# A change to a kernel

A Trainium2 kernel in raw Bass. Each change is traced through the code before it is run; then its result is given, and at the end why.

## The inputs

From the reference program:

~~~python
kernel_name = 'mk_flamingo_gated_d2_seqx_r2_8d3599'
~~~

The reference program's inputs, by name, type and shape:

~~~text
x: float32 [8, 512, 512]
ctx_1024: float32 [8, 77, 512]
g_xattn: float32 [2]
g_ffn: float32 [2]
L0_xattn_Wq: float32 [512, 512]
L0_xattn_bq: float32 [512]
L0_xattn_Wk: float32 [512, 512]
L0_xattn_bk: float32 [512]
L0_xattn_Wv: float32 [512, 512]
L0_xattn_bv: float32 [512]
L0_xattn_Wo: float32 [512, 512]
L0_xattn_bo: float32 [512]
L0_ffn_router_w: float32 [512, 8]
L0_ffn_router_b: float32 [8]
L0_ffn_routed_w1: float32 [8, 512, 256]
L0_ffn_routed_w3: float32 [8, 512, 256]
L0_ffn_routed_w2: float32 [8, 256, 512]
L0_ffn_shared_w1: float32 [2, 512, 256]
L0_ffn_shared_w3: float32 [2, 512, 256]
L0_ffn_shared_w2: float32 [2, 256, 512]
L1_ffn_w1: float32 [2048, 512]
L1_ffn_conv_w: float32 [2048, 1, 3]
L1_ffn_conv_b: float32 [2048]
L1_ffn_w2: float32 [512, 2048]
~~~

## The kernel

This version passes the check below. Parts that the changes do not touch are left out, as marked.

~~~python
from contextlib import ExitStack
import concourse.bass as bass
from concourse import mybir
F32 = mybir.dt.float32
FR = mybir.dt.float32r
BF16 = mybir.dt.bfloat16
I32 = mybir.dt.int32
U32 = mybir.dt.uint32
ALU = mybir.AluOpType
ACT = mybir.ActivationFunctionType
AX = mybir.AxisListType
ds = bass.ds
# ... lines 13 to 19 left out
def flamingo(nc, x, ctx, ctxT, gates, wqT, wkT, wvT, woT, bq, bk, bv, bo, router_w, router_b,
             w13, w2e, w1T, conv_w, conv_b, w2T, out):
    B, C, D = ctx.shape
    T = x.shape[0]
    S = T // B
    KD = D // P
    NT = T // P
    TB = S // P
    HD = 32
    H = D // HD
    HG = P // HD
    NG = H // HG
    CP = C + C % 2
    E = router_w.shape[2]
# ... lines 34 to 51 left out
    def tile_rows(t, first, n=1):
        if n == 1:
            return t[ds(first * P, P), :]
        return t[ds(first * P, n * P), :].rearrange("(n p) d -> p n d", p=P)
    with ExitStack() as top:
        def keep(name, shape, dt):
            return top.enter_context(nc.sbuf_tensor(name, shape, dt))
# ... lines 59 to 68 left out
        n.C = C
# ... lines 70 to 86 left out
        n.S = S
        n.SCALE = SCALE
        n.T = T
        n.TB = TB
# ... lines 91 to 141 left out
def attention(nc, n):
    B, C, D, S, KD, NT, TB, HD, H, HG, NG, E = n.B, n.C, n.D, n.S, n.KD, n.NT, n.TB, n.HD, n.H, n.HG, n.NG, n.E
# ... lines 144 to 146 left out
    GC = HG * C
    with ExitStack() as ctx:
        def sb(name, shape, dt, c=ctx):
            return c.enter_context(nc.sbuf_tensor(name, shape, dt))
        def sem(name, c=ctx):
            return c.enter_context(nc.semaphore(name))
        wq = sb("wq", [P, 2, KD, D], FR)
        wo = sb("wo", [P, 2, KD, D], FR)
        kc = sb("k_all", [P, B, NG, C], F32)
        vc = sb("v_all", [C, B, D], F32)
        kbd = sb("k_blocks", [P, 2, NG, GC], FR)
        vbd = sb("v_blocks", [C, 2, H, P], FR)
# ... lines 159 to 164 left out
        with ExitStack() as c1:
            wraw = sb("wraw", [P, 4, KD, D], F32, c1)
            wkv = sb("wkv", [P, 2, 2, KD, D], FR, c1)
            craw = sb("craw", [P, KD, B * C], F32, c1)
            cts = sb("cts", [P, 2, KD, B * C], FR, c1)
            bk_s = sb("bk_s", [P, NG], F32, c1)
            bv_s = sb("bv_s", [C, D], F32, c1)
# ... lines 172 to 190 left out
            def _(sp):
                sp.dma_start(craw[:], n.ctxT).then_inc(ctx_in, 16)
                for i, w in enumerate((n.wkT, n.wvT, n.wqT, n.woT)):
# ... lines 194 to 196 left out
                sp.dma_start(bv_s[:], n.bv.partition_broadcast(C)).then_inc(small_in, 16)
# ... lines 198 to 219 left out
            def _(dve):
# ... lines 221 to 228 left out
                for half_b in range(2):
                    for m in range(NG):
                        dve.wait_ge(kv_full, use + 1)
                        bs = slice(half_b * B // 2, (half_b + 1) * B // 2)
                        dve.tensor_scalar(kc[:, bs, m, :],
                                          kv_ps[use % 4][:, 0:B // 2 * C].rearrange("p (b c) -> p b c", c=C),
                                          bk_s[:, m:m + 1], None, ALU.add).then_inc(kv_free, 1)
                        use += 1
                for b in range(B):
                    dve.wait_ge(kv_full, use + 1)
                    dve.tensor_tensor(vc[:, b], kv_ps[use % 4][0:C, :], bv_s[:], ALU.add).then_inc(kv_free, 1)
# ... lines 240 to 243 left out
                dve.tensor_scalar(bo_t[:], bo_s[:], tg[:, 0:1], None, ALU.mult)
            @block.tensor
            def _(pe):
                use = 0
                pe.wait_ge(lo_done, 2)
                N = B // 2 * C
# ... lines 250 to 262 left out
                for bb in range(B):
                    pe.wait_ge(kv_free, use - 3)
                    for k in range(KD):
                        for pa, pb in PASSES:
                            mm = pe.matmul(kv_ps[use % 4][0:C, :], cts[:, pa, k, bb * C:(bb + 1) * C],
# ... lines 268 to 276 left out
        prob = sb("prob", [P, 2, H, C], F32)
        pT = sb("pT", [C, 2, H, W2], FR)
        oT = sb("oT", [P, 2, NG, W2], FR)
        xres = sb("xres", [P, 2, D], F32)
        x1 = sb("x1", [P, 2, D], F32)
# ... lines 282 to 294 left out
        s_ps = ctx.enter_context(nc.psum_tensor("s_ps", [P, NG, 512], F32))
# ... lines 296 to 299 left out
        mv1_done = sem("mv1_done")
        mv2_done = sem("mv2_done")
        st_done = sem("st_done")
        rs_tmp = sem("rs_tmp")
        rs1_done = sem("rs1_done")
        rs2_done = sem("rs2_done")
        xn_done = sem("xn_done")
# ... lines 307 to 313 left out
        s_full = sem("s_full")
# ... lines 315 to 337 left out
        def before(s, first, front, back):
            if isinstance(s, int):
                return max(0, min(s + 1, NSTEP)) * front + max(0, s) * first + max(0, s - 1) * back
            return s * (front + first + back) + (front - back)
# ... lines 342 to 347 left out
        def plan(mid, back, front):
            t = (["x0", "x1"] if front else []) + ([("p", 0, g) for g in range(NG)] if mid else []) \
                + (["n0", "n1"] if back else []) + ([("p", 1, g) for g in range(NG)] if mid else [])
            m = (["o0", "o1", "w0", "w1"] if back else []) + (["q0", "q1"] if front else []) \
                + (["r0", "r1"] if back else [])
            return {u: i for i, u in enumerate(t)}, {u: i for i, u in enumerate(m)}
# ... lines 354 to 362 left out
        def _(sp):
            def run(s, b, mid, back, front, par=None):
                par = s % 2 if par is None else par
                if front:
                    if not (isinstance(s, int) and s < 0):
                        sp.wait_ge(xn_done, (s + 1) * 2)
                    sp.dma_start(xin[:], tile_rows2(n.x, s + 1)).then_inc(x_in, 16)
                if back:
                    sp.dma_start(xres[:], tile_rows2(n.x, s - 1)).then_inc(xres_in, 16)
                    for j in range(2):
                        sp.wait_ge(m_free, m_base(s) + plan(mid, back, front)[1][f"w{j}"] + 1)
                        sp.dma_start(n.tile_rows(n.x1_d, (s - 1) * 2 + j), x1[:, j]).then_inc(x1_out, 16)
# ... lines 375 to 383 left out
        def _(pool):
            def rstd(mv_sem, count, mv, ve, rs, out_sem, tmp_count):
                pool.wait_ge(mv_sem, count)
                pool.tensor_tensor(ve[:], mv[:, :, 1], eps[:], ALU.add).then_inc(rs_tmp, 1)
                pool.wait_ge(rs_tmp, tmp_count)
                pool.tensor_tensor(rs[:], ve[:], half[:], ALU.pow).then_inc(out_sem, 1)
            def run(s, b, mid, back, front, par=None):
                par = s % 2 if par is None else par
                tmp = before(s, 0, 1, 1)
                if front:
                    rstd(mv1_done, s * 2 + 4, mv1, ve1, rs1, rs1_done, tmp + 1)
# ... lines 395 to 398 left out
                if mid:
                    normalise(s, 0)
                if back:
                    rstd(mv2_done, s * 2, mv2, ve2, rs2, rs2_done, tmp + (2 if front else 1))
                if mid:
                    normalise(s, 1)
            def normalise(s, j):
                pool.wait_ge(ri_done, s * 2 + j + 1)
                pool.tensor_tensor(prob[:, j], prob[:, j], ri[:, j].unsqueeze(2).to_broadcast([P, H, C]),
                                   ALU.mult).then_inc(p_done, 1)
            whole(pool, run)
        @block.scalar
        def _(act):
# ... lines 412 to 414 left out
            def run(s, b, mid, back, front, par=None):
                par = s % 2 if par is None else par
                tb, mb = t_base(s), m_base(s)
                t, m = plan(mid, back, front)
                def keys(b):
                    for i in range(HG):
                        q = slice(i * HD, (i + 1) * HD)
                        act.activation(kbd[q, 0, :, i * C:(i + 1) * C], kc_heads(q, b),
# ... lines 423 to 432 left out
                if mid:
                    exps(0)
                if back:
                    for i, u in enumerate(("o0", "o1")):
# ... lines 437 to 439 left out
                if mid and par == 0:
# ... lines 441 to 445 left out
                if mid:
                    exps(1)
                    for g in range(NG):
                        tcopy(("p", 0, g), pT[:, 0, g * HG:(g + 1) * HG, 0:P], C)
# ... lines 450 to 458 left out
                if mid:
                    for g in range(NG):
                        tcopy(("p", 1, g), pT[:, 0, g * HG:(g + 1) * HG, P:W2], C)
            whole(act, run)
        @block.vector
        def _(dve):
            def run(s, b, mid, back, front, par=None):
                par = s % 2 if par is None else par
                tb, mb = t_base(s), m_base(s)
                t, m = plan(mid, back, front)
                hb = before(s, 0, 4, 2)
                sb0 = before(s, 0, 2, 2)
                def keys(b):
                    for i in range(HG):
                        q = slice(i * HD, (i + 1) * HD)
                        dve.wait_ge(bd_hi, b * 2 * HG + i + 1)
                        hi = kbd[q, 0, :, i * C:(i + 1) * C].bitcast(F32)
                        dve.tensor_tensor(kbd[q, 1, :, i * C:(i + 1) * C],
# ... lines 477 to 484 left out
                def softmax_in(j):
                    for pair in range(2):
                        dve.wait_ge(s_full, s * 4 + 2 * j + pair + 1)
                        hs = slice(pair * H // 2, (pair + 1) * H // 2)
                        sc = s_ps[:, 2 * pair:2 * pair + 2, 0:GC].rearrange("p g (i c) -> p g i c", c=C)
                        mxp = mx[:, j, hs].rearrange("p (g i) -> p g i", i=HG)
                        dve.tensor_reduce(mxp, sc, AX.X, ALU.max).then_inc(mx_done, 1)
                        dve.wait_ge(mx_done, s * 4 + 2 * j + pair + 1)
                        dve.tensor_tensor(prob[:, j, hs].rearrange("p (g i) c -> p g i c", i=HG), sc,
                                          mxp.unsqueeze(3).to_broadcast([P, 2, HG, C]), ALU.subtract).then_inc(s_sub, 1)
                def softmax_sum(j):
                    dve.wait_ge(e_done, s * 4 + 2 * j + 2)
                    dve.tensor_reduce(sm[:, j], prob[:, j], AX.X, ALU.add).then_inc(sum_done, 1)
                    dve.wait_ge(sum_done, s * 2 + j + 1)
                    dve.reciprocal(ri[:, j], sm[:, j]).then_inc(ri_done, 1)
                def norm_stats(src_of, st, mv, done, base):
                    for j in range(2):
                        dve.bn_stats(st[:, j], src_of(j)).then_inc(st_done, 1)
                    for j in range(2):
                        hold(dve, st_done, base + j + 1, n.passed_dve)
                        dve.bn_aggr(mv[:, j], st[:, j]).then_inc(done, 1)
                if front:
                    dve.wait_ge(x_in, s * 16 + 32)
                    norm_stats(lambda j: xin[:, j], st1, mv1, mv1_done, sb0)
                if mid:
                    softmax_in(0)
                if front:
                    dve.wait_ge(rs1_done, s + 2)
                    for j in range(2):
                        dve.tensor_scalar(xn[:, j], xin[:, j], mv1[:, j, 0:1], rs1[:, j:j + 1], ALU.subtract,
                                          ALU.mult).then_inc(xn_done, 1)
                if back:
                    for i, u in enumerate(("o0", "o1")):
# ... lines 518 to 520 left out
                if mid and par == 0:
# ... lines 522 to 525 left out
                if mid:
# ... lines 527 to 531 left out
                if back:
# ... lines 533 to 535 left out
                    for j in range(2):
                        u = f"w{j}"
                        dve.wait_ge(m_full, mb + m[u] + 1)
                        dve.scalar_tensor_tensor(out=x1[:, j], in0=m_ps[:, m[u] % 2], scalar=tg[:, 0:1], in1=xres[:, j],
                                                 op0=ALU.mult, op1=ALU.add).then_inc(m_free, 1)
                    dve.wait_ge(m_free, mb + m["w1"] + 1)
                    norm_stats(lambda j: x1[:, j], st2, mv2, mv2_done, sb0 + (2 if front else 0))
                if mid:
                    for g in range(NG):
                        hs = slice(g * HG, (g + 1) * HG)
                        tlow(("p", 0, g), pT[:, 1, hs, 0:P], pT[:, 0, hs, 0:P], C)
# ... lines 547 to 550 left out
                if back:
                    dve.wait_ge(rs2_done, s)
                    if not (isinstance(s, int) and s <= 1):
                        dve.wait_ge(xn2_out, (s - 1) * 32)
                    for j in range(2):
                        dve.tensor_scalar(xn2[:, j], x1[:, j], mv2[:, j, 0:1], rs2[:, j:j + 1], ALU.subtract,
                                          ALU.mult).then_inc(xn2_done, 1)
# ... lines 558 to 578 left out
                if mid:
                    for g in range(NG):
                        hs = slice(g * HG, (g + 1) * HG)
                        tlow(("p", 1, g), pT[:, 1, hs, P:W2], pT[:, 0, hs, P:W2], C)
            whole(dve, run)
        @block.tensor
        def _(pe):
            def run(s, b, mid, back, front, par=None):
                par = s % 2 if par is None else par
                tb, mb = t_base(s), m_base(s)
                t, m = plan(mid, back, front)
# ... lines 590 to 595 left out
                def scores(j):
                    for g in range(NG):
                        if g % 2 == 0 and not (isinstance(s, int) and s * 4 + 2 * j + g // 2 < 2):
                            pe.wait_ge(s_sub, s * 4 + 2 * j + g // 2 - 1)
                        for pa, pb in PASSES:
                            mm = pe.matmul(s_ps[:, g, 0:GC], qT[:, par, pa, g, j * P:(j + 1) * P], kbd[:, pb, g, :],
                                           start=((pa, pb) == PASSES[0]), stop=((pa, pb) == PASSES[-1]))
                        if g % 2:
                            mm.then_inc(s_full, 1)
                def prob_transposes(j):
                    pe.wait_ge(p_done, s * 2 + j + 1)
                    for g in range(NG):
                        t_room(("p", j, g))
                        for i in range(HG):
                            mm = pe.transpose(t_ps[0:C, t[("p", j, g)] % 2, i * P:(i + 1) * P], prob[:, j, g * HG + i, :],
                                              ident[:])
                        mm.then_inc(t_full, 1)
                if mid:
# ... lines 614 to 630 left out
                if mid:
                    scores(1)
                if front:
                    pe.wait_ge(xn_done, s * 2 + 4)
# ... lines 635 to 650 left out
                if mid:
                    prob_transposes(0)
                if front:
                    pe.wait_ge(t_free, tb + t["x1"] + 1)
# ... lines 655 to 680 left out
                if mid:
                    prob_transposes(1)
            whole(pe, run)
def experts(nc, n):
    NT, E, KD, D, KH, HID, NSH, NE = n.NT, n.E, n.KD, n.D, n.KH, n.HID, n.NSH, n.NE
# ... lines 686 to 695 left out
    with ExitStack() as ctx:
        def sb(name, shape, dt):
            return ctx.enter_context(nc.sbuf_tensor("e_" + name, shape, dt))
        def sem(name):
            return ctx.enter_context(nc.semaphore("e_" + name))
        def psum(name, shape, dt=F32):
            return ctx.enter_context(nc.psum_tensor("e_" + name, shape, dt))
# ... lines 703 to 709 left out
        before = sb("before", [P, P], BF16)
# ... lines 711 to 715 left out
        tiles = sb("tiles", [P, E], F32)
        tcum = sb("tcum", [P, E], F32)
        first = sb("first", [P, E + 1], F32)
# ... lines 719 to 745 left out
        s_ps = psum("s_ps", [P, 512])
# ... lines 747 to 983 left out
        def _(dve):
# ... lines 985 to 1005 left out
            for e in range(E):
                ins = dve.tensor_tensor_scan(cum[:, e], onesf[:], tot[:, e], 0.0, ALU.mult, ALU.add)
# ... lines 1008 to 1010 left out
            then(dve.tensor_reduce(tiles[:], big[:], AX.X, ALU.add))
            then(dve.tensor_scalar(tiles[:], tiles[:], float(MT), None, ALU.max))
            then(dve.tensor_tensor_scan(tcum[:], onesf[:, 0:E], tiles[:], 0.0, ALU.mult, ALU.add))
            dve.tensor_tensor(first[:, 0:E], tcum[:], tiles[:], ALU.subtract)
            then(dve.tensor_copy(first[:, E:E + 1], tcum[:, E - 1:E]))
            dve.tensor_tensor(bounds[:], first[:], least[:], ALU.subtract).then_inc(bounds_done, 1)
            then(dve.tensor_tensor(base[:], cum[:], tot[:], ALU.subtract))
            then(dve.scalar_tensor_tensor(out=base[:], in0=first[:, 0:E].unsqueeze(2).to_broadcast([P, E, NT]),
                                          scalar=float(P), in1=base[:], op0=ALU.mult, op1=ALU.add))
            then(dve.tensor_tensor(pos[:], r_ps[:, 0].rearrange("p (t e) -> p t e", e=E),
                                   base[:].rearrange("p e t -> p t e"), ALU.add))
            for s in range(2):
                ins = dve.tensor_tensor(sel[:, s], hot[:, s], pos[:], ALU.mult)
            then(ins)
            then(dve.tensor_reduce(posf[:], sel[:], AX.X, ALU.add))
# ... lines 1026 to 1029 left out
            then(dve.tensor_scalar(gate[:, 0], den[:], tg[:, 2:3], None, ALU.mult))
            then(dve.tensor_tensor(gate[:, 1], gate[:, 0], ex[:], ALU.mult))
# ... lines 1032 to 1034 left out
            def shared(t, lead=True, last=False):
                for i in range(NSH):
                    dve.wait_ge(sg_done, t * NSH + i + 1)
                    dve.tensor_tensor(hh[:, i], u_ps[:, i, HID:2 * HID], sg[:, i], ALU.mult).then_inc(hh_done, 1)
# ... lines 1039 to 1047 left out
            def add_shared(t):
# ... lines 1049 to 1052 left out
                dve.scalar_tensor_tensor(out=x2[:], in0=y_ps[:], scalar=tg[:, 2:3], in1=xr[:], op0=ALU.mult,
                                         op1=ALU.add).then_inc(x2_done, 1)
            def routed(r, last):
                g = r + NT
                dve.wait_ge(sg_done, g + NT * (NSH - 1) + 1)
                dve.tensor_tensor(hh[:, 0], u_ps[:, 0, HID:2 * HID], sg[:, 0], ALU.mult).then_inc(hh_done, 1)
# ... lines 1059 to 1063 left out
            def quantise(c):
# ... lines 1065 to 1067 left out
                dve.tensor_scalar(raw, raw, inv[:, i:i + 1], MAGIC, ALU.mult, ALU.add).then_inc(fq_steps, 1)
# ... lines 1069 to 1082 left out
            dve.tensor_reduce(inv[:], s_ps[:, 0:2 * NC].rearrange("p (i c) -> p i c", c=NC), AX.X, ALU.add).then_inc(mean_steps, 1)
            dve.wait_ge(mean_steps, 1)
            dve.tensor_scalar(mean[:], inv[:], 1.0 / (D * DH), EPS_Q, ALU.mult, ALU.max).then_inc(mean_steps, 1)
# ... lines 1086 to 1102 left out
        def _(pe):
            pe.wait_ge(consts, 1)
            pe.wait_ge(chosen_done, 1)
            for i, m in enumerate((before, ones)):
# ... lines 1107 to 1121 left out
            def down(g, pars):
                pe.wait_ge(h_lo, g + 1)
                for i, par in enumerate(pars):
# ... lines 1125 to 1160 left out
            pe.matmul(s_ps[:, 0:2 * NC], fones[:], asum[:].rearrange("p i c -> p (i c)"), start=True,
# ... lines 1162 to 1193 left out
def fuse(nc, n):
    B, C, D, KD, NT, TB = n.B, n.C, n.D, n.KD, n.NT, n.TB
    ident, tg, gate, slot = n.ident, n.tg, n.gate, n.slot
    with ExitStack() as ctx:
        def sb(name, shape, dt=F32):
            return ctx.enter_context(nc.sbuf_tensor(name, shape, dt))
        def sem(name):
            return ctx.enter_context(nc.semaphore(name))
        def psum(name, shape):
            return ctx.enter_context(nc.psum_tensor(name, shape, F32))
        x1 = sb("f_x1", [P, 2, TB, D])
# ... lines 1205 to 1209 left out
        craw = sb("f_craw", [C, 2, D])
        ctraw = sb("f_ctraw", [P, 2, KD, C])
        xn = sb("f_xn", [P, TB, D])
        xT = sb("f_xT", [P, TB, KD, P])
        pr = sb("pr", [P, TB, C])
        prT = sb("prT", [C, TB, P])
        x3 = sb("x3", [P, TB, D])
# ... lines 1217 to 1219 left out
        mv = sb("f_mv", [P, 2, TB, 2])
        ve = sb("f_ve", [P, 2, TB])
        rs = sb("f_rs", [P, 2, TB])
        nmr = sb("nmr", [P, 2, TB])
        nm = sb("nm", [P, TB])
# ... lines 1225 to 1234 left out
        s_ps = psum("f_s_ps", [P, TB, P])
# ... lines 1236 to 1244 left out
        comb = sem("comb")
        st_done = sem("f_st_done")
        mv1_done = sem("f_mv1_done")
        mv2_done = sem("f_mv2_done")
        ve_done = sem("f_ve_done")
        rs1_done = sem("f_rs1_done")
        rs2_done = sem("f_rs2_done")
        nmr1_done = sem("nmr1_done")
        nmr2_done = sem("nmr2_done")
        xn_done = sem("f_xn_done")
        t_full = sem("f_t_full")
        t_copied = sem("f_t_copied")
        s_full = sem("f_s_full")
        nm_done = sem("nm_done")
        e_done = sem("f_e_done")
        p_full = sem("p_full")
        p_copied = sem("p_copied")
        ri_done = sem("f_ri_done")
        rt_done = sem("rt_done")
        o_full = sem("o_full")
        x3_done = sem("x3_done")
        x4_done = sem("x4_done")
        am_done = sem("am_done")
        amc_done = sem("amc_done")
        ami_done = sem("ami_done")
        sc_done = sem("sc_done")
        q_done = sem("q_done")
        xd_done = sem("xd_done")
        x3_out = sem("x3_out")
        xd_out = sem("xd_out")
        def steps(eng, run, straight=3):
            run(-1, False, False, True, 1)
            run(0, False, True, True, 0)
            last = B // 2 - straight // 2
            if last > 1:
                with eng.Fori(1, last) as i:
                    run(i * 2 - 1, True, True, True, 1)
                    run(i * 2, True, True, True, 0)
            for s in range(last * 2 - 1, B + 1):
                run(s, True, s < B, s < B - 1, s % 2)
        def whole(eng, run):
            steps(eng, run, 1)
        def loads(s):
            return not isinstance(s, int) or 0 <= s < B - 2
        def half_of(s):
            return (s + 1) // 2
        assert B % 2 == 0 and B >= 4
        block = ctx.enter_context(nc.Block())
        @block.sync
        def _(sp):
            def load(b, par):
                sp.dma_start(x1[:, par], n.tile_rows(n.x2_d, b * TB, TB)).then_inc(ld_in[par], 16)
                sp.dma_start(craw[:, par], n.ctx[ds(b, 1)].rearrange("o c d -> c (o d)")).then_inc(ld_in[par], 16)
                sp.dma_start(ctraw[:, par], n.ctxT[:, :, ds(b * C, C)]).then_inc(ld_in[par], 16)
            def run(s, back, mid, front, par):
                if mid:
                    sp.wait_ge(x3_done, (s + 1) * TB)
                    sp.dma_start(n.tile_rows(n.x3_d, s * TB, TB), x3[:]).then_inc(x3_out, 16)
                    if loads(s):
                        load(s + 2, par)
                if back:
                    sp.wait_ge(xd_done, s * TB)
                    sp.dma_start(n.tile_rows(n.xd_d, (s - 1) * TB, TB), xd[:]).then_inc(xd_out, 16)
            for b in range(2):
                load(b, b)
            sp.dma_start(cwr[:], n.conv_w).then_inc(cwr_in, 16)
            sp.dma_start(n.cb[:], n.conv_b).then_inc(cwr_in, 16)
            steps(sp, run)
            sp.wait_ge(x3_out, B * 16)
            sp.wait_ge(xd_out, B * 16)
        @block.gpsimd
        def _(pool):
            def gather(b, par):
                pool.tensor_copy(ycol[:, par], slot[:, :, ds(b * TB, TB)]).then_inc(ycol_done, 1)
                hold(pool, ycol_done, b + 1, n.passed_pool)
                for i, y in enumerate((y1, y2)):
                    for j in range(TB):
                        pool.indirect_dma_start(out=y[:, par, j], out_offset=None, in_=n.ys_d[:, :],
                                                in_offset=bass.IndirectOffsetOnAxis(ap=ycol[:, par, i, j:j + 1], axis=0)
                                                ).then_inc(y_in[par], 16)
            def rstd(which, mv_sem, count, out_sem, ve_count):
                pool.wait_ge(mv_sem, count)
                pool.tensor_tensor(ve[:, which], mv[:, which, :, 1], eps[:], ALU.add).then_inc(ve_done, 1)
                pool.wait_ge(ve_done, ve_count)
                pool.tensor_tensor(rs[:, which], ve[:, which], half[:], ALU.pow).then_inc(out_sem, 1)
            def run(s, back, mid, front, par):
                if loads(s):
                    hold(pool, comb, (s + 1) * 2 * TB, n.passed_pool)
                    gather(s + 2, par)
# ... lines 1334 to 1343 stand in the diff
            gather(1, 1)
            pool.wait_ge(cwr_in, 32)
            pool.tensor_scalar(n.cw[:], cwr[:], n.mean[:, 0:1], None, ALU.mult)
            pool.tensor_scalar(n.g2[:], n.mean[:, 1:2], tg[:, 3:4], 1.0 / 127.0, ALU.mult, ALU.mult)
            steps(pool, run)
            pool.wait_ge(fw_in, 32)
        @block.scalar
        def _(act):
            def run(s, back, mid, front, par):
                if mid:
                    for j in range(TB):
                        act.wait_ge(t_full, s * TB + j + 1)
                        act.activation(xT[:, j], t_ps[:, j % 2], ACT.Copy).then_inc(t_copied, 1)
                if back:
                    act.wait_ge(nmr2_done, s)
                    if not (isinstance(s, int) and s == 1):
                        act.wait_ge(xd_done, (s - 1) * TB)
                    for j in range(TB):
                        act.activation(xq[:, j], x3[:, j], ACT.Identity, bias=nmr[:, 1, j:j + 1],
                                       scale=rs[:, 1, j:j + 1]).then_inc(x4_done, 1)
                if mid:
                    act.wait_ge(nm_done, s + 1)
                    for j in range(TB):
                        act.activation(pr[:, j], s_ps[:, j, 0:C], ACT.Exp, bias=nm[:, j:j + 1],
                                       accum_out=su[:, j:j + 1]).then_inc(e_done, 1)
                    act.wait_ge(p_full, s + 1)
                    act.activation(prT[:], p_ps[0:C], ACT.Copy).then_inc(p_copied, 1)
                if back:
                    act.wait_ge(sc_done, s)
                    for j in range(TB):
                        act.activation(xq[:, j], xq[:, j], ACT.Copy, bias=MAGIC, scale=sc[:, j:j + 1]).then_inc(q_done, 1)
                if front:
                    act.wait_ge(nmr1_done, s + 2)
                    for j in range(TB):
                        act.activation(xn[:, j], x1[:, 1 - par, j], ACT.Identity, bias=nmr[:, 0, j:j + 1],
                                       scale=rs[:, 0, j:j + 1]).then_inc(xn_done, 1)
            whole(act, run)
        @block.vector
        def _(dve):
            def stats(which, src, mv_sem, base):
                for j in range(TB):
                    dve.bn_stats(st[:, which, j], src[:, j]).then_inc(st_done, 1)
# ... lines 1386 to 1399 stand in the diff
                o = 1 - par
                if back:
                    dve.wait_ge(rs2_done, s)
                    dve.scalar_tensor_tensor(out=nmr[:, 1], in0=mv[:, 1, :, 0], scalar=-1.0, in1=rs[:, 1], op0=ALU.mult,
                                             op1=ALU.mult).then_inc(nmr2_done, 1)
                if front:
                    dve.tensor_copy(gcol[:, o], gate[:, :, ds((s + 1) * TB, TB)]).then_inc(gcol_done, 1)
# ... lines 1407 to 1418 stand in the diff
                        dve.tensor_reduce(am[:, j:j + 1], xq[:, j], AX.X, ALU.max, apply_absolute_value=True).then_inc(am_done, 1)
                    dve.wait_ge(am_done, s * TB)
                    dve.tensor_scalar(am[:], am[:], EPS_Q, None, ALU.max).then_inc(amc_done, 1)
                    dve.wait_ge(amc_done, s)
                    dve.reciprocal(ami[:], am[:]).then_inc(ami_done, 1)
# ... lines 1424 to 1437 stand in the diff
                    for j in range(TB):
# ... lines 1439 to 1458 stand in the diff
            def run(s, back, mid, front, par):
                if not mid:
                    return
                for j in range(TB):
                    pe.wait_ge(xn_done, s * TB + j + 1)
                    if not (isinstance(s, int) and s * TB + j < 2):
                        pe.wait_ge(t_copied, s * TB + j - 1)
                    for k in range(KD):
                        mm = pe.transpose(t_ps[:, j % 2, k], xn[:, j, k * P:(k + 1) * P], ident[:])
                    mm.then_inc(t_full, 1)
                for j in range(TB):
                    pe.wait_ge(t_copied, s * TB + j + 1)
                    for k in range(KD):
                        mm = pe.matmul(s_ps[:, j, 0:C], xT[:, j, k], ctraw[:, par, k], start=(k == 0), stop=(k == KD - 1))
                mm.then_inc(s_full, 1)
                pe.wait_ge(e_done, s * TB + TB)
                for j in range(TB):
                    mm = pe.transpose(p_ps[0:C, j], pr[:, j], ident[:])
                mm.then_inc(p_full, 1)
                pe.wait_ge(p_copied, s + 1)
                for j in range(TB):
                    if not (isinstance(s, int) and s * TB + j < 2):
                        pe.wait_ge(x3_done, s * TB + j - 1)
                    pe.matmul(o_ps[:, j % 2], prT[:, j], craw[:, par], start=True, stop=True).then_inc(o_full, 1)
            whole(pe, run)
def ffn(nc, n):
    B, S, D, KD, NT, TB, DH, KF = n.B, n.S, n.D, n.KD, n.NT, n.TB, n.DH, n.KF
    ident, w1q, w2q, cw, cb, g2 = n.ident, n.w1q, n.w2q, n.cw, n.cb, n.g2
    RING = 4
    with ExitStack() as ctx:
        def sb(name, shape, dt=F32, c=ctx):
            return c.enter_context(nc.sbuf_tensor("b_" + name, shape, dt))
        def sem(name, c=ctx):
            return c.enter_context(nc.semaphore("b_" + name))
        xd = sb("xd", [P, TB, D])
        xdT = sb("xdT", [P, 2, KD, TB, P], FR)
        av = sb("av", [P, RING, S])
        h = sb("h", [P, 2, KF, S])
        hq = sb("hq", [P, KF, S], BF16)
        am = sb("am", [P, S])
        mx = sb("mx", [P, TB])
        mxc = sb("mxc", [P, TB])
        mi = sb("mi", [P, TB])
        s2 = sb("s2", [P, TB])
        d2 = sb("d2", [P, 2, TB])
        srow = sb("srow", [P, S])
        x3 = sb("x3", [P, 2, TB, D])
        f_ps = ctx.enter_context(nc.psum_tensor("b_f_ps", [P, RING, 512], F32))
        t_ps = ctx.enter_context(nc.psum_tensor("b_t_ps", [P, 512], F32))
        q_ps = ctx.enter_context(nc.psum_tensor("b_q_ps", [P, TB, P], F32))
        o_ps = ctx.enter_context(nc.psum_tensor("b_o_ps", [P, 2, D], F32))
        xd_in = sem("xd_in")
        x3_in = [sem("x3_in0"), sem("x3_in1")]
        t_full = sem("t_full")
        t_hi = sem("t_hi")
        t_lo = sem("t_lo")
        f_full = sem("f_full")
        mid_tap = sem("mid_tap")
        prev_tap = sem("prev_tap")
        conv_done = sem("conv_done")
        h_done = sem("h_done")
        am_done = sem("am_done")
        amt_full = sem("amt_full")
        scale_steps = sem("scale_steps")
        row_full = sem("row_full")
        row_done = sem("row_done")
        u_done = sem("u_done")
        hq_done = sem("hq_done")
        o_full = sem("o_full")
        o_done = sem("o_done")
        out_done = sem("out_done")
        def whole(run):
            def steps(eng):
                run(-1, False, False, False, True, 1)
                run(0, True, False, False, True, 0)
                run(1, True, True, False, True, 1)
                run(2, True, True, True, True, 0)
                run(3, True, True, True, B > 4, 1)
                if B > 4:
                    with eng.Fori(2, B // 2 - 1) as i:
# ... lines 1539 to 1552 left out
        def _(sp):
            def run(s, f1, quant, f2, front, par):
# ... lines 1555 to 1558 left out
                if quant:
                    if not (isinstance(s, int) and s < 3):
                        sp.wait_ge(out_done, (s - 2) * 16)
                    sp.dma_start(x3[:, 1 - par], n.tile_rows(n.x3_d, (s - 1) * TB, TB)).then_inc(x3_in[1 - par], 16)
                if f2:
                    sp.wait_ge(o_done, (s - 1) * TB)
                    sp.dma_start(n.tile_rows(n.out, (s - 2) * TB, TB), x3[:, par]).then_inc(out_done, 16)
# ... lines 1566 to 1568 left out
        def _(pool):
            def run(s, f1, quant, f2, front, par):
                if not quant:
                    return
                for m in range(KF):
                    if m == 0:
                        pool.wait_ge(row_done, s)
                    pool.tensor_tensor(h[:, 1 - par, m], h[:, 1 - par, m], srow[:], ALU.mult).then_inc(u_done, 1)
# ... lines 1577 to 1607 left out
        def _(dve):
            def run(s, f1, quant, f2, front, par):
                def outputs(j):
                    dve.wait_ge(o_full, (s - 2) * TB + j + 1)
                    dve.wait_ge(x3_in[par], s // 2 * 16)
                    dve.scalar_tensor_tensor(out=x3[:, par, j], in0=o_ps[:, j % 2], scalar=d2[:, par, j:j + 1],
                                             in1=x3[:, par, j], op0=ALU.mult, op1=ALU.add).then_inc(o_done, 1)
# ... lines 1615 to 1619 left out
                if quant:
                    dve.wait_ge(h_done, s * KF)
                    dve.tensor_reduce(am[:], h[:, 1 - par].rearrange("p m t -> p t m"), AX.X, ALU.max,
# ... lines 1623 to 1626 left out
                for m in range(KF + 1):
                    if f1 and m < KF:
# ... lines 1629 to 1631 left out
                        dve.scalar_tensor_tensor(out=a[:, 1:S], in0=f[:, 0:S - 1], scalar=cw[:, m, 0:1], in1=a[:, 1:S],
                                                 op0=ALU.mult, op1=ALU.add).then_inc(prev_tap, 1)
                        dve.wait_ge(prev_tap, u)
                        dve.scalar_tensor_tensor(out=a[:, 0:S - 1], in0=f[:, 1:S], scalar=cw[:, m, 2:3], in1=a[:, 0:S - 1],
                                                 op0=ALU.mult, op1=ALU.add).then_inc(conv_done, 1)
                    if f2 and m in (1, 3):
                        outputs(2 + m // 2)
                    if quant and m == 2:
                        dve.wait_ge(amt_full, s)
                        dve.tensor_reduce(mx[:], q_ps[:], AX.X, ALU.max).then_inc(scale_steps, 1)
# ... lines 1642 to 1645 left out
                        dve.tensor_scalar(d2[:, 1 - par], mxc[:], g2[:], None, ALU.mult)
                        dve.wait_ge(scale_steps, s * 4 - 1)
                        dve.tensor_scalar(s2[:], mi[:], 127.0, None, ALU.mult).then_inc(scale_steps, 1)
# ... lines 1649 to 1709 left out
def kernel(x, ctx_1024, g_xattn, g_ffn, L0_xattn_Wq, L0_xattn_bq, L0_xattn_Wk, L0_xattn_bk, L0_xattn_Wv,
# ... lines 1711 to 1722 left out
    B, S, D = x.shape
# ... lines 1724 to 1759 left out
~~~

## The check

Each version is built for the chip and then run in the instruction-level simulator with its race detector on. The run must end, and the outputs must be finite and agree with the reference within bounds. A version can fail by a data race, a semaphore race, a deadlock, NaN or inf, wrong values, a read of memory that it has not written, or a refusal by the build. The simulator fills memory that was never written with NaN and refuses most reads of bytes that still belong to an earlier tile.

## Change 1, to the kernel above

~~~diff
--- before.py
+++ after.py
@@ -1334,10 +1334,12 @@
                 if isinstance(s, int) and s == 0:
                     pool.dma_start(n.w1q[:].rearrange("p k f -> p (k f)"), n.w1q_d[:, :]).then_inc(fw_in, 16)
                     pool.dma_start(n.w2q[:].rearrange("p k f -> p (k f)"), n.w2q_d[:, :]).then_inc(fw_in, 16)
-                if mid:
-                    rstd(1, mv2_done, (s + 1) * TB, rs2_done, s * 2 + 2)
                 if front:
-                    rstd(0, mv1_done, (s + 2) * TB, rs1_done, s * 2 + 3)
+                    if mid:
+                        pool.wait_ge(xn_done, (s + 1) * TB)
+                    rstd(0, mv1_done, (s + 2) * TB, rs1_done, s * 2 + 2 if mid else 1)
+                if mid:
+                    rstd(1, mv2_done, (s + 1) * TB, rs2_done, s * 2 + (3 if front else 2))
             pool.memset(half[:], -0.5)
             pool.memset(eps[:], EPS_LN)
             gather(0, 0)
@@ -1386,14 +1388,13 @@
                 for j in range(TB):
                     hold(dve, st_done, base + j + 1, n.passed_dve)
                     dve.bn_aggr(mv[:, which, j], st[:, which, j]).then_inc(mv_sem, 1)
-            def combine(s, o, tiles, first):
-                b = s + 1
-                k = b * 2 * TB + (0 if first else 2 * len(tiles))
-                for j in tiles:
+            def combine(s, o):
+                k = (s + 1) * 2 * TB
+                for j in range(TB):
                     dve.scalar_tensor_tensor(out=y1[:, o, j], in0=y1[:, o, j], scalar=gcol[:, o, 0, j:j + 1],
                                              in1=x1[:, o, j], op0=ALU.mult, op1=ALU.add).then_inc(comb, 1)
-                for i, j in enumerate(tiles):
-                    dve.wait_ge(comb, k + i + 1)
+                for j in range(TB):
+                    dve.wait_ge(comb, k + j + 1)
                     dve.scalar_tensor_tensor(out=x1[:, o, j], in0=y2[:, o, j], scalar=gcol[:, o, 1, j:j + 1],
                                              in1=y1[:, o, j], op0=ALU.mult, op1=ALU.add).then_inc(comb, 1)
             def run(s, back, mid, front, par):
@@ -1407,12 +1408,7 @@
                     dve.wait_ge(gcol_done, s + 2)
                     dve.wait_ge(y_in[o], half_of(s) * 32 * TB + 32 * TB)
                     dve.wait_ge(ld_in[o], half_of(s) * 48 + 48)
-                    combine(s, o, range(0, TB // 2), True)
-                if mid:
-                    dve.wait_ge(s_full, s + 1)
-                    dve.tensor_reduce(nm[:], s_ps[:, :, 0:C], AX.X, ALU.max, negate=True).then_inc(nm_done, 1)
-                if front:
-                    combine(s, o, range(TB // 2, TB), False)
+                    combine(s, o)
                 if back:
                     for j in range(TB):
                         dve.wait_ge(x4_done, (s - 1) * TB + j + 1)
@@ -1424,14 +1420,21 @@
                     dve.tensor_scalar(dq[:], am[:], 1.0 / 127.0, None, ALU.mult)
                     dve.wait_ge(ami_done, s)
                     dve.tensor_scalar(sc[:], ami[:], 127.0, None, ALU.mult).then_inc(sc_done, 1)
+                if front:
+                    dve.wait_ge(comb, (s + 2) * 2 * TB)
+                    stats(0, x1[:, o], mv1_done, s * 2 * TB + TB if mid else 0)
+                if mid:
+                    dve.wait_ge(s_full, s + 1)
+                    dve.tensor_reduce(nm[:], s_ps[:, :, 0:C], AX.X, ALU.max, negate=True).then_inc(nm_done, 1)
+                if front:
+                    dve.wait_ge(rs1_done, s + 2)
+                    dve.scalar_tensor_tensor(out=nmr[:, 0], in0=mv[:, 0, :, 0], scalar=-1.0, in1=rs[:, 0], op0=ALU.mult,
+                                             op1=ALU.mult).then_inc(nmr1_done, 1)
                 if mid:
                     dve.wait_ge(e_done, s * TB + TB)
                     dve.reciprocal(ri[:], su[:]).then_inc(ri_done, 1)
                     dve.wait_ge(ri_done, s + 1)
                     dve.tensor_scalar(rt[:], ri[:], tg[:, 1:2], None, ALU.mult).then_inc(rt_done, 1)
-                if front:
-                    dve.wait_ge(comb, (s + 2) * 2 * TB)
-                if mid:
                     dve.wait_ge(rt_done, s + 1)
                     if not (isinstance(s, int) and s == 0):
                         dve.wait_ge(x3_out, s * 16)
@@ -1439,20 +1442,15 @@
                         dve.wait_ge(o_full, s * TB + j + 1)
                         dve.scalar_tensor_tensor(out=x3[:, j], in0=o_ps[:, j % 2], scalar=rt[:, j:j + 1], in1=x1[:, par, j],
                                                  op0=ALU.mult, op1=ALU.add).then_inc(x3_done, 1)
-                    dve.wait_ge(x3_done, s * TB + TB)
-                    stats(1, x3, mv2_done, s * 2 * TB + TB)
-                if front:
-                    stats(0, x1[:, o], mv1_done, (s + 1) * 2 * TB)
                 if back:
                     if not (isinstance(s, int) and s == 1):
                         dve.wait_ge(xd_out, (s - 1) * 16)
                     for j in range(TB):
                         dve.wait_ge(q_done, (s - 1) * TB + j + 1)
                         dve.tensor_scalar(xd[:, j], xq[:, j], MAGIC, dq[:, j:j + 1], ALU.subtract, ALU.mult).then_inc(xd_done, 1)
-                if front:
-                    dve.wait_ge(rs1_done, s + 2)
-                    dve.scalar_tensor_tensor(out=nmr[:, 0], in0=mv[:, 0, :, 0], scalar=-1.0, in1=rs[:, 0], op0=ALU.mult,
-                                             op1=ALU.mult).then_inc(nmr1_done, 1)
+                if mid:
+                    dve.wait_ge(x3_done, s * TB + TB)
+                    stats(1, x3, mv2_done, s * 2 * TB + (2 * TB if front else TB))
             whole(dve, run)
         @block.tensor
         def _(pe):
~~~

### Trace

1. Hunks in order, all in `fuse`.
 - Pool `run`: `rstd(0)` now precedes `rstd(1)`, there is a new `xn_done` wait, and the `ve_done` targets change. Touched: `ve`, `rs`, `mv`.
 - `combine`: one pass over all TB tiles. Touched: `y1`, `y2`, `x1[:, o]`, `gcol`, `comb`.
 - DVE front: a single `combine(s, o)`; the `nm` reduction is removed from between the two halves.
 - DVE middle: `stats(0)`, then `nm`, then `nmr[:, 0]`, now sit after the `am`/`sc` block and before `ri`/`rt`.
 - DVE tail: `stats(1)` moves after `xd`; the old `stats(0)` and `nmr[:, 0]` are removed. The `st_done` bases change.

2. `comb` counts. Each step adds 2·TB. At step -1, k = 0: TB increments from the y1 loop, then waits 1..TB. At step s, k = (s+1)·2·TB, which equals the total from steps -1..s-1. The second loop waits k+j+1 before writing `x1[:, o, j]`, so the first-loop read of that slice and the write of `y1[:, o, j]` are both complete. The end total is (s+2)·2·TB, the value awaited before `stats(0, x1[:, o], ...)`. On Pool, `hold(pool, comb, (s + 1) * 2 * TB, ...)` still means tile s is fully combined.

3. `st_done` bases. Step -1: `s * 2 * TB + TB if mid else 0` parses as a conditional over the whole sum, so the base is 0 and the total becomes TB. Step 0: `stats(0)` base TB, then `stats(1)` base 2·TB, total 3·TB. Step s begins at TB+2sTB: bases s·2·TB+TB and s·2·TB+2·TB. At s = B-1 there is no front: `stats(1)` base is s·2·TB+TB, equal to the starting total. `hold` is left out, but its arguments are still increasing values of one semaphore.

4. `ve_done` targets. Step -1: 1. Step 0: `rstd(0)` 2, `rstd(1)` 3. Step s starts at 2s+1: targets 2s+2 and 2s+3. Step B-1 starts at 2B-1, and the mid-only target s·2+2 = 2B matches. Pool is the only engine incrementing it, and each target is waited on before the next increment.

5. Can early `rstd(0)` overwrite `rs[:, 0]` still being read? At step s, act has to finish `xn` for tile s, which it does at step s-1. That brings `xn_done` to (s+1)·TB: exactly the new wait. At s = 0 that is TB, from step -1. The DVE reader that forms `nmr[:, 0]` precedes act through `nmr1_done`, so it is covered by the same wait. The prior `pow` reading `ve[:, 0]` also lies upstream of that `xn`. `pool.wait_ge(xn_done, (s + 1) * TB)` therefore orders all three.

6. Can `nmr[:, 0]` or `xn` be overwritten too soon? DVE writes `nmr[:, 0]` after `rs1_done` s+2, which follows that Pool wait, so act's old bias reads are over. Act writes the next `xn` after `nmr1_done` s+2. DVE issues that after `s_full` s+1, and act itself waited `t_full` (s+1)·TB earlier in its step; PE has finished its transposes of the old `xn`.

7. `mv[:, 0]` and `st[:, 0]` are rewritten earlier. Pool's earlier read of `mv[:, 0]` ended before `rs1_done` s+1, awaited by DVE at step s-1. The old `nmr` instruction reads it on DVE itself. At s ≥ 1, `x4_done` for this step comes from act after its `nmr1_done` s+1 wait. At s = 0 there is no back block, but the reader precedes, in DVE's FIFO, `combine` and its `comb` waits, and then `stats(0)` with its `st_done` holds. `st` is consumed by an aggregate whose `mv1_done` led to `rs1_done`.

8. `rstd(1)` after the move. It waits `mv2_done` (s+1)·TB, produced by `stats(1)` in the same step. Old readers of `rs[:, 1]` are DVE's `nmr[:, 1]` and act's `xq`; DVE waits all `x4_done` s·TB in the back block before that `stats(1)`. Pool's former `mv[:, 1]` and `ve[:, 1]` reads ended before `rs2_done` s, awaited at the top of DVE's step. The order holds.

9. `nm` moved behind `am`/`sc`. Its writer still has `dve.wait_ge(s_full, s + 1)`. The act reader of the prior step finished through `e_done` s·TB, awaited by DVE in step s-1. `s_ps` is read by DVE, then by act after `nm_done`; PE next writes it after waiting `e_done`. No two engines meet in that bank.

10. `x3` and `xd`. The `x3` write keeps `rt_done`, `x3_out` s·16 and `o_full`; act's reads of the old `x3` ended by `x4_done`. `stats(1)` keeps `x3_done` s·TB+TB. The intervening `xd` block reads `xq` and `dq`; `dq` precedes `sc`, whose `sc_done` leads to `q_done`, which DVE awaits. Its output buffer still has the `xd_out` wait.

11. Does a cycle exist? Middle step s: DVE combines with `y_in` from Pool's gather of step s-1, issued before that step's `rstd`. It then awaits `x4_done`; act can give that after PE's transposes and `nmr2_done`, both of which depend on step s-1 and the head of s. DVE sends `sc_done`, makes `mv1_done`, and awaits `s_full`, which needs only `t_copied`. It sends `nm_done`, then awaits `rs1_done`; Pool needs `xn_done` (s+1)·TB from act step s-1 and the `mv1_done` just sent, and is no longer blocked behind `mv2_done`. Then `e_done`, `o_full`, `x3_done`, `q_done`, `mv2_done` follow. Act awaits `nmr1_done` last, and DVE has already issued it before `e_done`.
 - First steps: -1 uses front only; `rstd(0)` has no `xn_done` wait there.
 - Last steps: B-1 omits `rs1_done`; B awaits `rs2_done` B, supplied by Pool at step B-1.

12. Loads and gathers. The load over `x1[:, par]` follows `x3_done` (s+1)·TB, after every tile-s reader including act's `xn`. `x1[:, o]` is written only after `ld_in[o]` and `y_in[o]`, unchanged. No new operand type appears, and arithmetic per element is unchanged.

13. Weighing: the riskiest access is Pool's early overwrite of `rs[:, 0]`; the `xn_done` wait closes it, and the deadlock walk finds Pool's reversed order consistent with DVE's. Counts agree at the first, middle and last steps. The remaining doubt lies in the unprinted `hold`. The forecast is a pass.

Verdict before the run: it passes the check (chance of passing: 92 in 100).

### Result

The version passed the check.

## Why change 1 passed

A near version failed with a data race:

~~~text
RaceCondition: Single-core race (core 0)
WRITE(f_rs) without proper synchronization with prior op READ(f_rs) which is Activation instruction #971, but this WRITE is only synchronized with Activation instructions through #970.
Prior Instruction I-6910 : ACT Activation wait:S[nmr1_done]>=1 out=[dt.float32@f_xn_set:[[2048, 128], [1, 512]]] in=[dt.float32@f_x1_set:[[4096, 128], [1, 512]], dt.float32@nmr_set:[[8, 128], [1, 1]], dt.float32@f_rs_set:[[8, 128], [1, 1]], 0] func=ActivationFunctionType.Identity  update:S[f_xn_done]++1
[cut]
~~~

From that version to this one:

~~~diff
--- before.py
+++ after.py
@@ -1336,4 +1336,6 @@
                     pool.dma_start(n.w2q[:].rearrange("p k f -> p (k f)"), n.w2q_d[:, :]).then_inc(fw_in, 16)
                 if front:
+                    if mid:
+                        pool.wait_ge(xn_done, (s + 1) * TB)
                     rstd(0, mv1_done, (s + 2) * TB, rs1_done, s * 2 + 2 if mid else 1)
                 if mid:
~~~

The riskiest place is the reordered Pool block. `rstd(0, ...)` writes `rs[:, 0]` for tile s+1 while ACT may still use `rs[:, 0, j:j + 1]` as the scale for tile s. In the kernel before the change, `rstd(1, mv2_done, (s + 1) * TB, ...)` came first. Its wait depended on `x3_done`, `o_full` and so on PE's `xn_done` waits up to (s+1)·TB, so ACT had finished.

With `rstd(0)` first on Pool, and DVE's `stats(0)`, which gives `mv1_done`, moved ahead of the `o_full` and `x3_done` waits, that chain is gone. The line `pool.wait_ge(xn_done, (s + 1) * TB)` restores it: at s = 0 it awaits TB, the whole of tile 0.

The near version lacks only this guarded wait. Its message names a WRITE of `f_rs` unordered with ACT's READ in I-6910, which waits `nmr1_done` >= 1 and increments `xn_done`. Since ACT waits `s + 2`, that read belongs to step -1. The writer is not printed; it is likely the `pow` of `rstd(0)` at step 0, where `back` is false, so no `x4_done` wait orders ACT indirectly.

The rule is the code's and the message's: a write needs a semaphore path from the earlier reader on another engine. The Trainium skill agrees that engines run independently and synchronise only through semaphores.

The trace in hindsight. The forecast was right. Step 5 decided it: it named the reader of `rs[:, 0]`, computed the wait as TB at s = 0, and tied it to the exact new line. The `ve_done` targets (1, then 2 and 3, then 2B at step B-1) and the `st_done` totals (TB, then 3·TB) recount correctly.

Steps 2, 3 and 7 use `hold`, whose body is left out; the simulator pass settles that doubt for the checker, though not for the chip. The pass also settles step 11's deadlock walk for this run. Step 5 did not say that the indirect order through `x4_done` is missing only at s = 0, which the near version's message likely shows.

To carry over. When two waits on one engine are swapped so that a write moves ahead of the later wait, list what that wait ordered indirectly, including other engines' reads of the overwritten buffer. Check the first steps too, where optional blocks and their waits are absent.
